# A change to a kernel

A Trainium2 kernel in raw Bass. Each change is traced through the code before it is run; then its result is given, and at the end why.

## The inputs

From the reference program:

~~~python
kernel_name = 'mk_prb_d1_jaxref_r8_7d6433'
~~~

The reference program's inputs, by name, type and shape:

~~~text
L0_attn_x: float32 [8, 512, 128]
L0_attn_W_Q: float32 [128, 128]
L0_attn_W_K: float32 [128, 128]
L0_attn_W_V: float32 [128, 128]
L0_attn_W_O: float32 [128, 128]
L0_ffn_Wg: float32 [8, 128]
L0_ffn_W1: float32 [8, 352, 128]
L0_ffn_W2: float32 [8, 128, 352]
L0_ffn_W3: float32 [8, 352, 128]
~~~

## The kernel

This version passes the check below. Parts that the changes do not touch are left out, as marked.

~~~python
from contextlib import ExitStack
import concourse.bass as bass
# ... lines 3 to 8 stand in the diff
P = 128
B, L, D = 8, 512, 128
H, HD = 16, 8
NT = L // P
TILES = B * NT
E, HID, TOPK = 8, 352, 2
EPS = 1e-5
G = 4
GROUPS = H // G
STEPS = GROUPS * NT
PAIRS = H // 2
TERMS = 6
ROWS = 2 * TERMS * HD
MROWS = 2 * 3
# ... lines 23 to 39 stand in the diff
    for _u in USES:
        if active(_b, _u):
            ORDER[(_b, _u[2], _u[3])] = len(ORDER)
def at(base, slope, d):
    return base + slope * d if not isinstance(d, int) else base + slope * d
def block_kernel(nc, x, w_q, w_k, w_v, w_o, w_g, w1, w2, w3, cos_t, sin_t, out):
    with ExitStack() as ctx:
        def sb(name, shape, dt=F32):
            return ctx.enter_context(nc.sbuf_tensor(name, shape, dt))
        def sem(name):
            return ctx.enter_context(nc.semaphore(name))
        ps = ctx.enter_context(nc.psum_tensor("ps", [P, 8, 512], F32))
        ps_s = ps[:, 0:2, :]
        ps_m = ps[:, 2:6, :]
# ... lines 54 to 61 stand in the diff
        woT = sb("woT", [P, D])
        cos_sb, sin_sb = sb("cos_sb", [P, L]), sb("sin_sb", [P, L])
        ident = sb("ident", [P, P])
        ident_bf = sb("ident_bf", [P, P], BF16)
        w1_sb = sb("w1_sb", [P, E, HID])
        w3_sb = sb("w3_sb", [P, E, HID])
        w2_sb = sb("w2_sb", [P, E, 3, D])
# ... lines 69 to 71 left out
        xn = sb("xn", [P, NT, D])
        xnT = sb("xnT", [P, L])
        v_stage = sb("v_stage", [P, NT, D])
        v_st = [sb(f"v_st{i}", [P, NT, H, 32]) for i in range(2)]
        rope_a, rope_b = sb("rope_a", [P, 2, L]), sb("rope_b", [P, 2, L])
        rest = sb("rest", [P, 2, L])
        parts = sb("parts", [P, 2, 3, L], BF16)
# ... lines 79 to 84 left out
        probs = sb("probs", [P, 8, L])
        ctx_sb = sb("ctx_sb", [P, L])
# ... lines 87 to 102 stand in the diff
        rot_made = sem("rot_made")
        scores_made, probs_made = sem("scores_made"), sem("probs_made")
        pv_done, ctx_copied = sem("pv_done"), sem("ctx_copied")
        max_scores, max_found = sem("max_scores"), sem("max_found")
        max_split, max_rows = sem("max_split"), sem("max_rows")
# ... lines 108 to 119 stand in the diff
        out_dram = out.rearrange("b (t p) d -> b p t d", p=P)
        def wait(eng, semaphore, value):
            if not isinstance(value, int):
                value = eng.to_reg(value)
# ... lines 124 to 150 stand in the diff
            for src, dst in ((w_q, wqT[:]), (w_k, wkT[:]), (w_v, wvg[:, 0:D]), (w_g, wvg[:, D:D + E]), (w_o, woT[:]),
                             (cos_t, cos_sb[:]), (sin_t, sin_sb[:])):
# ... lines 153 to 158 stand in the diff
                sp.dma_start(w2_sb[0:n, :, c, :], w2[h0:h0 + n]).then_inc(ffn_w_loaded, 16)
            def step(b, s, d):
# ... lines 161 to 179 left out
                for u in USES:
                    if u[0] == s and u[2] == "maxT" and active(b, u):
                        grp, n = GROUPS * b + u[3], use_no(b, "maxT", u[3], d)
                        wait(sp, misc_emptied, n + 1)
                        pb = (b + u[3] // GROUPS) % 2
# ... lines 185 to 195 stand in the diff
            pe.wait_ge(consts, 3)
            pe.wait_ge(rot_made, 1)
            def shared(b, u, d):
# ... lines 199 to 219 left out
                                                woT[:], start=True, stop=True)
                elif kind == "xnT":
# ... lines 222 to 227 stand in the diff
                        last = nc.tensor.matmul(ps_misc[:, t * (D + E):(t + 1) * (D + E)],
                                                xnT[:, (t0 + t) * P:(t0 + t + 1) * P], wvg[:], start=True, stop=True)
# ... lines 230 to 233 left out
            def step(b, s, d):
# ... lines 235 to 268 left out
                if 0 <= n < STEPS * B:
# ... lines 270 to 274 left out
                    if pk == 0 and pg == 0:
                        pe.wait_ge(v_placed, at(n // STEPS + 1, 1, d))
                    for j in range(G):
                        last = nc.tensor.matmul(ps_ctx[32 * j:32 * j + 32, :], v_st[pb][:, pk, G * pg + j, :],
                                                probs[:, 4 * (ps_ % 2) + j, :], start=(pk == 0), stop=(pk == NT - 1))
# ... lines 280 to 339 stand in the diff
                kind, rel = u[2], u[3]
                if kind not in ("maxT", "ctxnT", "xnT", "v0", "v1"):
# ... lines 342 to 344 left out
                if kind == "maxT":
                    if GROUPS * b + rel >= 1:
                        act.wait_ge(max_rows, at(32 * (GROUPS * b + rel), 32 * GROUPS, d))
                    nc.scalar.copy(mrow[:], ps_misc.bitcast(BF16)[0:3 * G, 0:L]).then_inc(misc_emptied, 1)
# ... lines 349 to 356 stand in the diff
                    if kind == "v0" and b + rel >= 1:
# ... lines 358 to 365 stand in the diff
                    t0, t1 = (0, NT) if b == -2 else (NT, TILES)
                    act.wait_ge(var_made, b + 3)
                    nc.scalar.activation(root[:, t0:t1], var[:, t0:t1], ACT.Sqrt).then_inc(root_made, 1)
                def exps(j0):
                    for j in (j0, j0 + 1):
                        n = 4 * (STEPS * b + s) + j
                        if j % 4 == 0 and n >= 8:
                            act.wait_ge(pv_done, at(n // 4 - 1, STEPS, d))
                        act.wait_ge(scores_made, at(n + 1, 4 * STEPS, d))
                        nc.scalar.activation(probs[:, n % 8, :], ps_s[:, j % 2, :], ACT.Exp,
                                             scale=float(HD) ** -0.5).then_inc(probs_made, 1)
                if live:
                    exps(0)
                pb, psn = (b, s - 1) if s else (b - 1, STEPS - 1)
                for u in USES:
# ... lines 381 to 428 stand in the diff
            def link(ins, per=None):
                ins.then_inc(dve_seq, 1)
# ... lines 431 to 446 left out
            def statistics(no, t0, t1):
# ... lines 448 to 467 left out
                dve.wait_ge(stat_seq, 3 * no + 3)
            def layer_norm(b, d):
                if b == -2:
                    dve.wait_ge(x_first, 16)
# ... lines 472 to 477 stand in the diff
                                                   mv[:, nt, 0], rstd[:, nt], ALU.subtract, ALU.mult)
                last.then_inc(xn_made, 1)
            def shared(b, u, d):
# ... lines 481 to 485 left out
                if kind == "ctxT":
# ... lines 487 to 490 left out
                    nc.vector.tensor_tensor(
                        ctxn[:, :, g * G * HD:(g + 1) * G * HD].rearrange("p q (j c) -> p q j c", j=G),
                        t4[:, :, :, 0:HD], ctx_r[:].rearrange("p q (j one) -> p q j one", one=1).to_broadcast(
# ... lines 494 to 501 stand in the diff
                    dst = (rope_a if kind in "qk" else rope_b)[:, 0 if kind[0] == "q" else 1, :]
                    nc.vector.tensor_tensor(dst, ps_misc[:], (cos_sb if kind in "qk" else sin_sb)[:],
                                            ALU.mult).then_inc(misc_emptied, 1)
            def step(b, s, d):
                g, kb = s // NT, s % NT
                grp = GROUPS * b + g + 2
                if 0 <= grp < GROUPS * B:
                    if kb == 0 and grp >= 2:
                        dve.wait_ge(max_split, at(grp - 1, GROUPS, d))
                    for half in (0, 1):
                        m = 2 * (NT * grp + kb) + half
                        dve.wait_ge(max_scores, at(m + 1, 2 * STEPS, d))
                        nc.vector.tensor_reduce(negm[:, g % 2, 2 * half:2 * half + 2, kb],
                                                ps_m[:, 2 * half:2 * half + 2, :], axis=AX.X, op=ALU.max,
                                                negate=True).then_inc(max_found, 1)
                if s == 0 and b == -1:
                    dve.wait_ge(x_rest, 16 * (B - 1))
# ... lines 519 to 590 stand in the diff
            def then(ins):
                made[0] += 1
                ins.then_inc(pool_seq, 1)
                pool.wait_ge(pool_seq, made[0])
# ... lines 595 to 598 left out
            for i in (0, 1):
                then(nc.gpsimd.memset(k_st[i][:], 0.0))
                for hh, base, sign in ((0, 2, -1), (1, -3, 1)):
                    v = k_st[i][ROWS:P, hh:H:2, :]
# ... lines 603 to 612 stand in the diff
                for ss in range(STEPS):
                    if ss % NT == 0 and 0 <= GROUPS * bb + ss // NT + 1 < GROUPS * B:
# ... lines 615 to 623 left out
            def step(b, s, d):
# ... lines 625 to 638 left out
                if s == 1 and 0 <= b + 1 < B:
# ... lines 640 to 643 left out
                    for t in range(NT):
                        last = nc.gpsimd.tensor_copy(v_st[(b + 1) % 2][:, t, :, 0:HD],
# ... lines 646 to 653 stand in the diff
                        wait(pool, terms_written, at(2 * TERMS * 16 * (b + 2), 2 * TERMS * 16, d))
                    i = 0
                    for qk, kind in ((0, "qrot"), (1, "krot")):
# ... lines 657 to 663 left out
                        if qk == 0:
# ... lines 665 to 682 stand in the diff
    import concourse.bacc as bacc
# ... lines 684 to 702 left out
~~~

## The check

Each version is built for the chip and then run in the instruction-level simulator with its race detector on. The run must end, and the outputs must be finite and agree with the reference within bounds. A version can fail by a data race, a semaphore race, a deadlock, NaN or inf, wrong values, a read of memory that it has not written, or a refusal by the build. The simulator fills memory that was never written with NaN and refuses most reads of bytes that still belong to an earlier tile. The race detector takes semaphore waits and drains, with what follows from them, as order. Queue order serves between TensorE's matmuls and transposes, except in the row-tile case below; on another engine it does not order a compute instruction's write after an earlier compute instruction's read, whatever the distance. It also counts as data races, when nothing orders them, two engines on one PSUM bank and 32-partition quadrant, reads included; two matmuls from different row tiles of one tiling mode into one bank and quadrant; and two Pool instructions in which different Q7 cores both read or both write the same 16 partitions, the cores being counted from each operand's start partition. A wait on an engine's compute instruction covers its earlier compute instructions. Most reads of SBUF or PSUM bytes last written under another tensor's name are refused, padding included.

## Change 1, to the kernel above

~~~diff
--- before.py
+++ after.py
@@ -3,6 +3,7 @@
 from concourse import mybir
 F32 = mybir.dt.float32
 BF16 = mybir.dt.bfloat16
+I32 = mybir.dt.int32
 ALU = mybir.AluOpType
 ACT = mybir.ActivationFunctionType
 AX = mybir.AxisListType
@@ -23,17 +24,25 @@
 Q_TERMS = [0, 1, 2, 0, 1, 0]
 K_TERMS = [0, 0, 0, 1, 1, 2]
 CH = [(0, 128), (128, 128), (256, 96)]
+XT = (TOPK * TILES * P + E * (P - 1)) // P
+XT += -XT % 4
+ROW = D + 1
 USES = [
     (1, "A", "maxT", 1), (2, "A", "ctxT", -1), (3, "A", "ctxnT", -1), (4, "A", "out", -1),
     (5, "A", "maxT", 2), (6, "A", "ctxT", 0), (7, "A", "xnT", 2),
     (8, "A", "v0", 2), (8, "B", "v1", 2), (9, "A", "maxT", 3), (10, "A", "ctxT", 1), (10, "B", "q", 2),
     (11, "A", "qrot", 2), (11, "B", "k", 2), (12, "A", "krot", 2), (13, "A", "maxT", 4), (14, "A", "ctxT", 2),
 ]
-PREP = ("xnT", "v0", "v1", "q", "qrot", "k", "krot")
+PER_BATCH = len(USES)
+ROUTE = B - 3
+USES.append((15, "A", "count", 0))
+EXPERTS_AT = 8
 def active(b, use):
     _, _, kind, rel = use
     if kind in ("maxT", "ctxT"):
         return 0 <= GROUPS * b + rel < GROUPS * B
+    if kind == "count":
+        return b == ROUTE
     return 0 <= b + rel < B
 ORDER = {}
 for _b in range(-2, B + 1):
@@ -54,8 +63,8 @@
         ps_ctx = ps[:, 6, :]
         ps_misc = ps[:, 7, :]
         x_sb = sb("x_sb", [P, TILES, D])
-        xnT_all = sb("xnT_all", [P, TILES * P])
-        logits = sb("logits", [P, TILES, E])
+        rows = sb("rows", [P, TILES, ROW])
+        logits = sb("logits", [P, E, TILES])
         wqT, wkT = sb("wqT", [P, D]), sb("wkT", [P, D])
         wqr, wkr = sb("wqr", [P, D]), sb("wkr", [P, D])
         wvg = sb("wvg", [P, D + E])
@@ -87,16 +96,42 @@
         ctx_r = sb("ctx_r", [P, NT, G])
         ctxn = sb("ctxn", [P, NT, D])
         ctxnT = sb("ctxnT", [P, L])
-        r_e = sb("r_e", [P, TILES, E])
-        r_s = sb("r_s", [P, TILES, E])
-        r_rank = sb("r_rank", [P, TILES, E])
-        r_cmp = sb("r_cmp", [P, TILES, E])
-        r_one = sb("r_one", [P, TILES])
-        cw = sb("cw", [P, TILES, E])
-        xcur = [sb(f"xcur{i}", [P, P]) for i in range(2)]
-        gate = [sb(f"gate{i}", [P, HID]) for i in range(2)]
-        hid = [sb(f"hid{i}", [P, HID]) for i in range(2)]
-        hidT = [sb(f"hidT{i}", [P, 3, P]) for i in range(2)]
+        r_e, r_s, r_eq = sb("r_e", [P, E, TILES]), sb("r_s", [P, E, TILES]), sb("r_eq", [P, E, TILES])
+        r_first, r_second = sb("r_first", [P, E, TILES]), sb("r_second", [P, E, TILES])
+        r_top = sb("r_top", [P, 2, TILES])
+        r_at = sb("r_at", [P, TILES])
+        r_sum = sb("r_sum", [P, TILES])
+        r_w = sb("r_w", [P, 2, TILES])
+        r_mask = sb("r_mask", [P, E, TILES], BF16)
+        r_cum = sb("r_cum", [P, E, TILES])
+        r_zero = sb("r_zero", [P, E * TILES])
+        cum_e = sb("cum_e", [P, E + 1])
+        n_e, tl_e, tinc_e, off_e = (sb(n, [P, E]) for n in ("n_e", "tl_e", "tinc_e", "off_e"))
+        r_cmp = sb("r_cmp", [P, E, TILES])
+        ex_cmp = sb("ex_cmp", [1, XT, E - 1])
+        ex_f = sb("ex_f", [1, XT])
+        ex_i = sb("ex_i", [1, XT], I32)
+        slot_f, slot = sb("slot_f", [P, 2, TILES]), sb("slot", [P, 2, TILES], I32)
+        io_i = sb("io_i", [P, XT], I32)
+        io_e = sb("io_e", [P, E])
+        io_n = sb("io_n", [P, TILES])
+        io_x = sb("io_x", [P, XT])
+        dest = sb("dest", [P, TILES], I32)
+        before = sb("before", [P, P], BF16)
+        ones_bf = sb("ones_bf", [P, P], BF16)
+        blank = sb("blank", [P, 8, ROW])
+        xt = [sb(f"xt{i}", [P, ROW]) for i in range(4)]
+        xT = [xn[:, i, :] for i in range(2)]
+        gate = [rest[:].rearrange("p k l -> p (k l)")[:, HID * i:HID * (i + 1)] for i in range(2)]
+        flat = parts[:].rearrange("p k t l -> p (k t l)").bitcast(F32)
+        hid = [flat[:, HID * i:HID * (i + 1)] for i in range(2)]
+        hidT = [flat[:, 2 * HID + 3 * P * i:2 * HID + 3 * P * (i + 1)].rearrange("p (c n) -> p c n", c=3)
+                for i in range(2)]
+        y_sb = [v_stage[:, i, :] for i in range(4)]
+        y_to = [sb(f"y_to{i}", [P, 1], I32) for i in range(4)]
+        y_in = [a[:].rearrange("p k (t d) -> p k t d", t=NT) for a in (rope_a, rope_b)]
+        slots = nc.dram_tensor("slots", (XT * P, ROW), F32).ap()
+        results = nc.dram_tensor("results", (2 * TILES * P + 8 * P, D), F32).ap()
         q_dram = nc.dram_tensor("q_terms", (2, 2, TERMS, HD * H, L), BF16).ap()
         x_first, x_rest, w_loaded, ffn_w_loaded = sem("x_first"), sem("x_rest"), sem("w_loaded"), sem("ffn_w_loaded")
         consts = sem("consts")
@@ -108,12 +143,19 @@
         misc_filled, misc_emptied = sem("misc_filled"), sem("misc_emptied")
         xn_made, v_placed, parts_made = sem("xn_made"), sem("v_placed"), sem("parts_made")
         terms_written, stacks_loaded = sem("terms_written"), sem("stacks_loaded")
-        xnT_kept = sem("xnT_kept")
-        dve_seq, pool_seq, stat_seq = sem("dve_seq"), sem("pool_seq"), sem("stat_seq")
+        rows_kept = sem("rows_kept")
+        dve_seq, pool_seq, stat_seq, r_seq = sem("dve_seq"), sem("pool_seq"), sem("stat_seq"), sem("r_seq")
         var_made, root_made = sem("var_made"), sem("root_made")
-        r_exp, r_shift, cw_made = sem("r_exp"), sem("r_shift"), sem("cw_made")
-        xcur_made, ab_made, gate_made, hid_made = sem("xcur_made"), sem("ab_made"), sem("gate_made"), sem("hid_made")
-        hT_made, hidT_made, y_made, y_added = sem("hT_made"), sem("hidT_made"), sem("y_made"), sem("y_added")
+        blank_made, iotas_made, slots_blank = sem("blank_made"), sem("iotas_made"), sem("slots_blank")
+        r_shift, r_exp, r_chosen, routed = sem("r_shift"), sem("r_exp"), sem("r_chosen"), sem("routed")
+        first_sent, second_sent, dest_moved = sem("first_sent"), sem("second_sent"), sem("dest_moved")
+        xt_loaded = [sem(f"xt_loaded{i}") for i in range(4)]
+        y_sent = [sem(f"y_sent{i}") for i in range(4)]
+        xT_made, xT_copied, up_done = sem("xT_made"), sem("xT_copied"), sem("up_done")
+        gate_made, hid_made = sem("gate_made"), sem("hid_made")
+        hT_made, hidT_copied, y_made, y_copied = sem("hT_made"), sem("hidT_copied"), sem("y_made"), sem("y_copied")
+        y_loaded = [sem(f"y_loaded{i}") for i in range(2)]
+        combined = sem("combined")
         stored = sem("stored")
         block = ctx.enter_context(nc.Block())
         x_dram = x.rearrange("b (t p) d -> b p t d", p=P)
@@ -124,27 +166,35 @@
                 eng.wait_ge(x_first, 16)
             eng.wait_ge(semaphore, value)
         def use_no(b, kind, rel, d):
-            return at(ORDER[(b, kind, rel)], len(USES), d)
+            return at(ORDER[(b, kind, rel)], PER_BATCH, d)
         def uses(b, s, slot):
             return [u for u in USES if u[0] == s and u[1] == slot and active(b, u)]
-        def pipeline(eng, step):
+        def pipeline(eng, step, experts):
             for b in (-2, -1):
                 for s in range(STEPS):
                     step(b, s, 0)
             for s in range(5):
                 step(0, s, 0)
-            with eng.Fori(0, (B - 2) // 2) as it:
+            with eng.Fori(0, (ROUTE - 1) // 2) as it:
                 for u in (0, 1):
                     for s in range(5, STEPS):
                         step(u, s, it * 2)
                     for s in range(5):
                         step(u + 1, s, it * 2)
-            for s in range(5, STEPS):
-                step(B - 2, s, 0)
-            for s in range(STEPS):
-                step(B - 1, s, 0)
+            for b in range(ROUTE - 1, B):
+                for s in range(5 if b == ROUTE - 1 else 0, STEPS):
+                    step(b, s, 0)
+                    if (b, s) == (B - 1, EXPERTS_AT):
+                        experts()
             for s in range(5):
                 step(B, s, 0)
+        def expert_loop(eng, tile, drain):
+            for j in range(4):
+                tile(j, 0)
+            with eng.Fori(1, XT // 4) as it:
+                for j in range(4):
+                    tile(j, it * 4)
+            drain()
         @block.sync
         def _(sp):
             sp.dma_start(x_sb[:, 0:NT, :], x_dram[0]).then_inc(x_first, 16)
@@ -153,6 +203,10 @@
                 sp.dma_start(dst, src).then_inc(w_loaded, 16)
             for b in range(1, B):
                 sp.dma_start(x_sb[:, NT * b:NT * (b + 1), :], x_dram[b]).then_inc(x_rest, 16)
+            wait(sp, blank_made, 1)
+            for j in range(0, XT, 8):
+                sp.dma_start(slots[j * P:(j + 8) * P].rearrange("(t p) n -> p t n", p=P), blank[:]
+                             ).then_inc(slots_blank, 16)
             sp.dma_start(w1_sb[:], w1).then_inc(ffn_w_loaded, 16)
             sp.dma_start(w3_sb[:], w3).then_inc(ffn_w_loaded, 16)
             for c, (h0, n) in enumerate(CH):
@@ -185,11 +239,36 @@
                         for pr in range(G // 2):
                             sp.dma_start(q_st[pb][ROWS:ROWS + MROWS, 2 * (u[3] % GROUPS) + pr, :],
                                          mrow[MROWS * pr:MROWS * (pr + 1), :]).then_inc(max_rows, 16)
-            pipeline(sp, step)
-            for b in range(B):
-                wait(sp, y_added, E * NT * (b + 1))
-                sp.dma_start(out_dram[b], x_sb[:, NT * b:NT * (b + 1), :]).then_inc(stored, 16)
-            wait(sp, stored, 16 * B)
+                if (b, s) == (B - 1, EXPERTS_AT + 1):
+                    for r in range(4):
+                        wait(sp, y_sent[r], 16 * XT // 4)
+                    load_results(0)
+                    load_results(1)
+                c = STEPS * (b - B + 1) + s - EXPERTS_AT - 2
+                if 0 <= c < B:
+                    wait(sp, combined, c + 1)
+                    if c + 2 < B:
+                        load_results(c + 2)
+                    if c < B - 1:
+                        sp.dma_start(out_dram[c], x_sb[:, NT * c:NT * (c + 1), :]).then_inc(stored, 16)
+            def load_results(c):
+                for k in (0, 1):
+                    src = results[(k * TILES + NT * c) * P:(k * TILES + NT * (c + 1)) * P]
+                    sp.dma_start(y_in[c % 2][:, k], src.rearrange("(t p) d -> p t d", p=P)
+                                 ).then_inc(y_loaded[c % 2], 16)
+            def experts():
+                wait(sp, second_sent, 16 * TILES)
+                def tile(j, d):
+                    if not (isinstance(d, int) and j < 4):
+                        wait(sp, xT_copied, d + (j - 3))
+                    r = j % 4
+                    sp.dma_start(xt[r][:], slots[bass.ds((d + j) * P, P), :]).then_inc(xt_loaded[r], 16)
+                expert_loop(sp, tile, lambda: None)
+            pipeline(sp, step, experts)
+            wait(sp, misc_emptied, len(ORDER))
+            c = B - 1
+            sp.dma_start(out_dram[c], x_sb[:, NT * c:NT * (c + 1), :]).then_inc(stored, 16)
+            sp.wait_ge(stored, 16 * B)
         @block.tensor
         def _(pe):
             pe.wait_ge(w_loaded, 7 * 16)
@@ -222,6 +301,11 @@
                     pe.wait_ge(xn_made, at(b + rel + 1, 1, d))
                     for t in range(NT):
                         last = nc.tensor.transpose(ps_misc[:, t * P:(t + 1) * P], xn[:, t, :], ident[:])
+                elif kind == "count":
+                    pe.wait_ge(r_chosen, 1)
+                    m = r_mask[:].rearrange("p e t -> p (e t)")
+                    nc.tensor.matmul(ps_misc[:, 0:E * TILES], before[:], m, start=True, stop=True)
+                    last = nc.tensor.matmul(ps_misc[:, E * TILES:2 * E * TILES], ones_bf[:], m, start=True, stop=True)
                 elif kind in ("v0", "v1"):
                     t0 = 2 * int(kind[1])
                     for t in (0, 1):
@@ -280,60 +364,70 @@
                     last.then_inc(pv_done, 1)
                 for u in uses(b, s, "B"):
                     shared(b, u, d)
-            pipeline(pe, step)
-            pe.wait_ge(ffn_w_loaded, 5 * 16)
-            pe.wait_ge(misc_emptied, len(ORDER))
-            pe.wait_ge(probs_made, 4 * STEPS * B)
-            pe.wait_ge(max_found, 2 * STEPS * B)
-            pe.wait_ge(ctx_copied, GROUPS * B)
-            def up(n, e, u, d):
-                if e == 0:
-                    pe.wait_ge(xcur_made, n // E + 1 if isinstance(d, int) else d + (u + 1))
-                if not (isinstance(d, int) and n < 2):
-                    pe.wait_ge(hid_made, (n - 1) if isinstance(d, int) else E * d + (E * u + e - 1))
-                for w, k in ((w1_sb, 0), (w3_sb, 1)):
-                    last = nc.tensor.matmul(ps[:, 2 * (e % 2) + k, 0:HID], xcur[u][:], w[:, e, :],
-                                            start=True, stop=True)
-                last.then_inc(ab_made, 1)
-            def down(n):
-                c, d = n
-                e = c % E
-                v = c if d is None else E * d + c
-                pe.wait_ge(hid_made, v + 1)
-                if not (d is None and c < 2):
-                    pe.wait_ge(hidT_made, v - 1)
-                for i, (h0, m) in enumerate(CH):
-                    last = nc.tensor.transpose(ps[0:m, 4 + e % 2, i * P:(i + 1) * P], hid[e % 2][:, h0:h0 + m],
-                                               ident[:])
-                last.then_inc(hT_made, 1)
-            def down2(n):
-                c, d = n
-                e = c % E
-                v = c if d is None else E * d + c
-                pe.wait_ge(hidT_made, v + 1)
-                if not (d is None and c < 2):
-                    pe.wait_ge(y_added, v - 1)
-                for i, (h0, m) in enumerate(CH):
-                    last = nc.tensor.matmul(ps[:, 6 + e % 2, 0:D], hidT[e % 2][0:m, i, :], w2_sb[0:m, e, i, :],
-                                            start=(i == 0), stop=(i == 2))
-                last.then_inc(y_made, 1)
-            def tile(u, d, first):
-                for e in range(E):
-                    c = E * u + e
-                    n = (c, None) if d is None else (c, d)
-                    up(c, e, u % 2, 0 if d is None else d)
-                    if not (first and c < 1):
-                        down((c - 1, d))
-                    if not (first and c < 2):
-                        down2((c - 2, d))
-            tile(0, None, True)
-            tile(1, None, False)
-            with pe.Fori(1, TILES // 2) as it:
-                tile(0, it * 2, False)
-                tile(1, it * 2, False)
-            down((E * TILES - 1, None))
-            down2((E * TILES - 2, None))
-            down2((E * TILES - 1, None))
+            def experts():
+                pe.wait_ge(ffn_w_loaded, 5 * 16)
+                pe.wait_ge(routed, 1)
+                pe.wait_ge(misc_emptied, ORDER[(B - 1, "ctxT", 0)] + 1)
+                pe.wait_ge(probs_made, 4 * (STEPS * (B - 1) + EXPERTS_AT + 1))
+                pe.wait_ge(max_found, 2 * STEPS * B)
+                pe.wait_ge(ctx_copied, GROUPS * (B - 1) + 2)
+                def expert_of(j, d):
+                    ap = ex_i[0:1, j:j + 1] if isinstance(d, int) else ex_i[0:1, bass.ds(d + j, 1)]
+                    return pe.value_load(ap, min_val=0, max_val=E - 1)
+                def turn(j, d):
+                    pe.wait_ge(xt_loaded[j % 4], 16 * (j // 4 + 1) if isinstance(d, int) else d * 4 + 16 * (j // 4 + 1))
+                    if not (isinstance(d, int) and j < 1):
+                        pe.wait_ge(xT_copied, d + j)
+                    nc.tensor.transpose(ps[:, 7, 0:P], xt[j % 4][:, 0:D], ident[:]).then_inc(xT_made, 1)
+                def up(j, d):
+                    e = expert_of(j, d)
+                    pe.wait_ge(xT_copied, d + (j + 1))
+                    if not (isinstance(d, int) and j < 2):
+                        pe.wait_ge(hid_made, d + (j - 1))
+                    for k, w in enumerate((w1_sb, w3_sb)):
+                        last = nc.tensor.matmul(ps[:, 2 * (j % 2) + k, 0:HID], xT[j % 2],
+                                                w[:, bass.ds(e, 1), :].rearrange("p a n -> p (a n)"),
+                                                start=True, stop=True)
+                    last.then_inc(up_done, 1)
+                def turn_hidden(j, d):
+                    pe.wait_ge(hid_made, d + (j + 1))
+                    if not (isinstance(d, int) and j < 2):
+                        pe.wait_ge(hidT_copied, 2 * d + 2 * (j - 1))
+                    for i, (h0, m) in enumerate(CH):
+                        last = nc.tensor.transpose(ps[0:m, 4 + j % 2, i * P:(i + 1) * P], hid[j % 2][:, h0:h0 + m],
+                                                   ident[:])
+                    last.then_inc(hT_made, 1)
+                def down(j, d):
+                    e = expert_of(j, d)
+                    pe.wait_ge(hidT_copied, 2 * d + 2 * (j + 1))
+                    if not (isinstance(d, int) and j < 1):
+                        pe.wait_ge(y_copied, d + j)
+                    for i, (h0, m) in enumerate(CH):
+                        last = nc.tensor.matmul(ps[:, 6, 0:D], hidT[j % 2][0:m, i, :],
+                                                w2_sb[0:m, bass.ds(e, 1), i, :].rearrange("p a n -> p (a n)"),
+                                                start=(i == 0), stop=(i == 2))
+                    last.then_inc(y_made, 1)
+                def tile(j, d):
+                    up(j, d)
+                    if not (isinstance(d, int) and j < 2):
+                        down(j - 2, d)
+                    if not (isinstance(d, int) and j + d == XT - 1):
+                        turn(j + 1, d)
+                    if not (isinstance(d, int) and j < 1):
+                        turn_hidden(j - 1, d)
+                turn(0, 0)
+                for j in range(4):
+                    tile(j, 0)
+                with pe.Fori(1, XT // 4 - 1) as it:
+                    for j in range(4):
+                        tile(j, it * 4)
+                for j in range(XT - 4, XT):
+                    tile(j, 0)
+                down(XT - 2, 0)
+                turn_hidden(XT - 1, 0)
+                down(XT - 1, 0)
+                pe.wait_ge(y_copied, XT)
+            pipeline(pe, step, experts)
         @block.scalar
         def _(act):
             def shared(b, u, d):
@@ -349,8 +443,6 @@
                 elif kind == "ctxnT":
                     nc.scalar.copy(ctxnT[:], ps_misc[:]).then_inc(misc_emptied, 1)
                 elif kind == "xnT":
-                    if b + rel >= 1:
-                        act.wait_ge(xnT_kept, at(b + rel, 1, d))
                     nc.scalar.copy(xnT[:], ps_misc[:]).then_inc(misc_emptied, 1)
                 else:
                     t0 = 2 * int(kind[1])
@@ -358,8 +450,8 @@
                         act.wait_ge(v_placed, at(b + rel, 1, d))
                     both = ps_misc[:, 0:2 * (D + E)].rearrange("p (t n) -> p t n", t=2)
                     nc.scalar.copy(v_stage[:, t0:t0 + 2, :], both[:, :, 0:D])
-                    nc.scalar.copy(logits[:, bass.ds(at(NT * (b + rel) + t0, NT, d), 2), :],
-                                   both[:, :, D:D + E]).then_inc(misc_emptied, 1)
+                    nc.scalar.copy(logits[:, :, bass.ds(at(NT * (b + rel) + t0, NT, d), 2)],
+                                   both[:, :, D:D + E].rearrange("p t e -> p e t")).then_inc(misc_emptied, 1)
             def step(b, s, d):
                 live = 0 <= b < B
                 if b < 0 and s == 0:
@@ -381,48 +473,44 @@
                     if (u[0], u[1]) == (psn, "B") and s and active(b, u):
                         shared(b, u, d)
                 n = STEPS * b + s - 1
-                if n >= NT and n % NT == 0 and n // NT <= GROUPS * B:
-                    grp = n // NT - 1
-                    act.wait_ge(pv_done, at(n, STEPS, d))
-                    if grp >= 1:
-                        key = (grp - 1) - GROUPS * b
-                        act.wait_ge(misc_filled, ctx_use(grp - 1, b, d) + 1)
-                    nc.scalar.copy(ctx_sb[:], ps_ctx[:]).then_inc(ctx_copied, 1)
+                if n >= NT and n % NT == 0 and n // NT <= GROUPS * B and (b, s) != (B - 1, EXPERTS_AT + 1):
+                    copy_context(n // NT - 1, b, d)
                 if live:
                     exps(2)
                 for u in uses(b, s, "A"):
                     shared(b, u, d)
+                if (b, s) == (B - 1, EXPERTS_AT):
+                    copy_context(GROUPS * b + 1, b, d)
+                if (b, s) == (ROUTE, 11):
+                    act.wait_ge(r_shift, 1)
+                    nc.scalar.activation(r_e[:], r_s[:], ACT.Exp).then_inc(r_exp, 1)
+            def copy_context(grp, b, d):
+                act.wait_ge(pv_done, at(NT * (grp + 1), STEPS, d))
+                if grp >= 1:
+                    act.wait_ge(misc_filled, ctx_use(grp - 1, b, d) + 1)
+                nc.scalar.copy(ctx_sb[:], ps_ctx[:]).then_inc(ctx_copied, 1)
             def ctx_use(grp, b, d):
                 for (bb, kind, rel), n in ORDER.items():
                     if kind == "ctxT" and GROUPS * bb + rel == grp:
-                        return at(n, len(USES), d)
-            pipeline(act, step)
-            act.wait_ge(r_shift, 1)
-            nc.scalar.activation(r_e[:], r_s[:], ACT.Exp).then_inc(r_exp, 1)
-            def pair(c, d):
-                e = c % E
-                v = c if d is None else E * d + c
-                act.wait_ge(ab_made, v + 1)
-                if not (d is None and c < 2):
-                    act.wait_ge(hid_made, v - 1)
-                nc.scalar.activation(gate[e % 2][:], ps[:, 2 * (e % 2), 0:HID], ACT.Silu).then_inc(gate_made, 1)
-                if d is None and c < 1:
-                    return
-                back(c - 1, d)
-            def back(c, d):
-                v = c if d is None else E * d + c
-                e = c % E
-                act.wait_ge(hT_made, v + 1)
-                if not (d is None and c < 2):
-                    act.wait_ge(y_made, v - 1)
-                nc.scalar.copy(hidT[e % 2][:, 0:2, :], ps[:, 4 + e % 2, 0:2 * P].rearrange("p (c n) -> p c n", c=2))
-                nc.scalar.copy(hidT[e % 2][0:96, 2, :], ps[0:96, 4 + e % 2, 2 * P:3 * P]).then_inc(hidT_made, 1)
-            for c in range(2 * E):
-                pair(c, None)
-            with act.Fori(1, TILES // 2) as it:
-                for c in range(2 * E):
-                    pair(c, it * 2)
-            back(E * TILES - 1, None)
+                        return at(n, PER_BATCH, d)
+            def experts():
+                def back(j, d):
+                    act.wait_ge(hT_made, d + (j + 1))
+                    if not (isinstance(d, int) and j < 2):
+                        act.wait_ge(y_made, d + (j - 1))
+                    nc.scalar.copy(hidT[j % 2][:, 0:2, :],
+                                   ps[:, 4 + j % 2, 0:2 * P].rearrange("p (c n) -> p c n", c=2))
+                    nc.scalar.copy(hidT[j % 2][0:CH[2][1], 2, :],
+                                   ps[0:CH[2][1], 4 + j % 2, 2 * P:3 * P]).then_inc(hidT_copied, 2)
+                def tile(j, d):
+                    act.wait_ge(up_done, d + (j + 1))
+                    if not (isinstance(d, int) and j < 2):
+                        act.wait_ge(hid_made, d + (j - 1))
+                    nc.scalar.activation(gate[j % 2], ps[:, 2 * (j % 2), 0:HID], ACT.Silu).then_inc(gate_made, 1)
+                    if not (isinstance(d, int) and j < 1):
+                        back(j - 1, d)
+                expert_loop(act, tile, lambda: back(XT - 1, 0))
+            pipeline(act, step, experts)
         @block.vector
         def _(dve):
             count = [0]
@@ -472,6 +560,7 @@
                     statistics(0, 0, NT)
                 if b + 2 >= 1:
                     dve.wait_ge(misc_filled, use_no(b - 1, "xnT", 2, d) + 1)
+                    dve.wait_ge(rows_kept, at(b + 2, 1, d))
                 for t in range(NT):
                     nt = bass.ds(at(NT * (b + 2) + t, NT, d), 1)
                     last = nc.vector.tensor_scalar(xn[:, t, :], x_sb[:, nt, :].rearrange("p a n -> p (a n)"),
@@ -494,8 +583,12 @@
                             [P, NT, G, HD]), ALU.mult).then_inc(misc_emptied, 1)
                 elif kind == "out":
                     sl = x_sb[:, bass.ds(at(NT * (b + rel), NT, d), NT), :]
+                    if b + rel == B - 1:
+                        dve.wait_ge(combined, B)
                     nc.vector.tensor_tensor(sl, ps_misc.rearrange("p (t n) -> p t n", t=NT), sl,
                                             ALU.add).then_inc(misc_emptied, 1)
+                elif kind == "count":
+                    place()
                 else:
                     if kind == "q" and b + rel >= 1:
                         dve.wait_ge(parts_made, at(b + rel, 1, d))
@@ -519,72 +612,135 @@
                     statistics(1, NT, TILES)
                 if s == 5 and 0 <= b + 2 < B:
                     layer_norm(b, d)
-                for slot in "AB":
-                    for u in uses(b, s, slot):
+                if (b, s) == (ROUTE, 10):
+                    shift_logits()
+                if (b, s) == (ROUTE, 12):
+                    scores()
+                if b == ROUTE and s in (13, 14):
+                    choose(s - 13)
+                for slot_ in "AB":
+                    for u in uses(b, s, slot_):
                         shared(b, u, d)
-            pipeline(dve, step)
-            chain = [tot]
+                if (b, s) == (ROUTE + 1, 0):
+                    place_rows()
+                c = STEPS * (b - B + 1) + s - EXPERTS_AT - 2
+                if 0 <= c < B:
+                    combine(c)
+            chain = [0]
             def then(ins):
                 chain[0] += 1
-                ins.then_inc(dve_seq, 1)
-                dve.wait_ge(dve_seq, chain[0])
-            def over(a, n=E):
-                return a.rearrange("p (t one) -> p t one", one=1).to_broadcast([P, TILES, n])
-            dve.wait_ge(misc_emptied, len(ORDER))
-            then(nc.vector.tensor_reduce(r_one[:], logits[:], axis=AX.X, op=ALU.max))
-            nc.vector.tensor_tensor(r_s[:], logits[:], over(r_one[:]), ALU.subtract).then_inc(r_shift, 1)
-            dve.wait_ge(r_exp, 1)
-            then(nc.vector.tensor_reduce(r_one[:], r_e[:], axis=AX.X, op=ALU.add))
-            then(nc.vector.reciprocal(r_one[:], r_one[:]))
-            then(nc.vector.tensor_tensor(r_s[:], r_e[:], over(r_one[:]), ALU.mult))
-            then(nc.vector.memset(r_rank[:], 0.0))
-            for j in range(E):
-                col = r_s[:, :, j:j + 1]
-                if j + 1 < E:
-                    nc.vector.tensor_tensor(r_cmp[:, :, j + 1:E], col.to_broadcast([P, TILES, E - j - 1]),
-                                            r_s[:, :, j + 1:E], ALU.is_ge)
-                then(nc.vector.tensor_tensor(r_cmp[:, :, 0:j + 1], col.to_broadcast([P, TILES, j + 1]),
-                                             r_s[:, :, 0:j + 1], ALU.is_gt))
-                then(nc.vector.tensor_tensor(r_rank[:], r_rank[:], r_cmp[:], ALU.add))
-            then(nc.vector.tensor_scalar(r_cmp[:], r_rank[:], float(TOPK), None, ALU.is_lt))
-            then(nc.vector.tensor_tensor(r_cmp[:], r_cmp[:], r_s[:], ALU.mult))
-            then(nc.vector.tensor_reduce(r_one[:], r_cmp[:], axis=AX.X, op=ALU.add))
-            then(nc.vector.tensor_scalar(r_one[:], r_one[:], 1e-20, None, ALU.add))
-            then(nc.vector.reciprocal(r_one[:], r_one[:]))
-            then(nc.vector.tensor_tensor(cw[:], r_cmp[:], over(r_one[:]), ALU.mult))
-            def pair(c, d, t_reg, t_off):
-                e = c % E
-                v = c if d is None else E * d + c
-                dve.wait_ge(gate_made, v + 1)
-                if not (d is None and c < 2):
-                    dve.wait_ge(hT_made, v - 1)
-                nc.vector.tensor_tensor(hid[e % 2][:], gate[e % 2][:], ps[:, 2 * (e % 2) + 1, 0:HID],
-                                        ALU.mult).then_inc(hid_made, 1)
-                if d is None and c < 2:
-                    return
-                add(c - 2, d)
-            def add(c, d):
-                e = c % E
-                v = c if d is None else E * d + c
-                dve.wait_ge(y_made, v + 1)
-                if not (d is None and c == 0):
-                    dve.wait_ge(y_added, v)
-                if d is None:
-                    t = c // E
-                    xs, w = x_sb[:, t, :], cw[:, t, e:e + 1]
+                ins.then_inc(r_seq, 1)
+                dve.wait_ge(r_seq, chain[0])
+            def by_tile(a):
+                return a.rearrange("p e t -> p t e")
+            def over_e(a, n=E):
+                return a.rearrange("p (one t) -> p one t", one=1).to_broadcast([P, n, TILES])
+            def over_t(a):
+                return a.rearrange("p (e one) -> p e one", one=1).to_broadcast([P, E, TILES])
+            def shift_logits():
+                dve.wait_ge(misc_emptied, ORDER[(ROUTE, "v1", 2)] + 1)
+                then(nc.vector.tensor_reduce(r_sum[:], by_tile(logits[:]), axis=AX.X, op=ALU.max))
+                nc.vector.tensor_tensor(r_s[:], logits[:], over_e(r_sum[:]), ALU.subtract).then_inc(r_shift, 1)
+            def scores():
+                dve.wait_ge(r_exp, 1)
+                then(nc.vector.tensor_reduce(r_sum[:], by_tile(r_e[:]), axis=AX.X, op=ALU.add))
+                then(nc.vector.reciprocal(r_sum[:], r_sum[:]))
+                then(nc.vector.tensor_tensor(r_s[:], r_e[:], over_e(r_sum[:]), ALU.mult))
+            def choose(k):
+                if k == 0:
+                    dve.wait_ge(iotas_made, 1)
+                one_hot = (r_first, r_second)[k]
+                then(nc.vector.tensor_reduce(r_top[:, k, :], by_tile(r_s[:]), axis=AX.X, op=ALU.max))
+                then(nc.vector.tensor_tensor(r_eq[:], r_s[:], over_e(r_top[:, k, :]), ALU.is_equal))
+                then(nc.vector.tensor_tensor(r_eq[:], r_eq[:], over_t(io_e[:]), ALU.mult))
+                then(nc.vector.tensor_reduce(r_at[:], by_tile(r_eq[:]), axis=AX.X, op=ALU.min))
+                then(nc.vector.tensor_tensor(one_hot[:], over_t(io_e[:]), over_e(r_at[:]), ALU.is_equal))
+                if k == 0:
+                    then(nc.vector.scalar_tensor_tensor(r_s[:], r_first[:], -4.0, r_s[:], op0=ALU.mult, op1=ALU.add))
                 else:
-                    t = d + c // E if c >= 0 else d - 1
-                    xs = x_sb[:, bass.ds(t, 1), :].rearrange("p a n -> p (a n)")
-                    w = cw[:, bass.ds(t, 1), e:e + 1].rearrange("p a n -> p (a n)")
-                nc.vector.scalar_tensor_tensor(xs, ps[:, 6 + e % 2, 0:D], w, xs,
-                                               op0=ALU.mult, op1=ALU.add).then_inc(y_added, 1)
-            for c in range(2 * E):
-                pair(c, None, None, None)
-            with dve.Fori(1, TILES // 2) as it:
-                for c in range(2 * E):
-                    pair(c, it * 2, None, None)
-            add(E * TILES - 2, None)
-            add(E * TILES - 1, None)
+                    nc.vector.tensor_tensor(r_mask[:], r_first[:], r_second[:], ALU.add).then_inc(r_chosen, 1)
+            def place():
+                total = ps_misc[:, E * TILES:2 * E * TILES]
+                flat = r_cum[:].rearrange("p e t -> p (e t)")
+                then(nc.vector.tensor_tensor_scan(flat, total, r_zero[:], 0.0, ALU.add, ALU.add))
+                then(nc.vector.tensor_copy(cum_e[:, 1:E + 1], r_cum[:, :, TILES - 1]))
+                then(nc.vector.tensor_tensor(flat, flat, total, ALU.subtract))
+                nc.vector.tensor_tensor(flat, flat, ps_misc[:, 0:E * TILES], ALU.add).then_inc(misc_emptied, 1)
+            def place_rows():
+                then(nc.vector.tensor_tensor(n_e[:], cum_e[:, 1:E + 1], cum_e[:, 0:E], ALU.subtract))
+                then(nc.vector.tensor_tensor(r_cmp[:], over_t(n_e[:]), over_e(io_n[:]), ALU.is_gt))
+                then(nc.vector.tensor_reduce(tl_e[:], r_cmp[:], axis=AX.X, op=ALU.add))
+                then(nc.vector.tensor_tensor_scan(tinc_e[:], tl_e[:], r_zero[:, 0:E], 0.0, ALU.add, ALU.add))
+                then(nc.vector.tensor_tensor(off_e[:], tinc_e[:], tl_e[:], ALU.subtract))
+                then(nc.vector.scalar_tensor_tensor(off_e[:], off_e[:], float(P), cum_e[:, 0:E], op0=ALU.mult,
+                                                    op1=ALU.subtract))
+                dve.wait_ge(misc_emptied, ORDER[(ROUTE, "count", 0)] + 1)
+                then(nc.vector.tensor_tensor(r_cum[:], r_cum[:], over_t(off_e[:]), ALU.add))
+                for k, one_hot in ((0, r_first), (1, r_second)):
+                    then(nc.vector.tensor_tensor(r_cmp[:], one_hot[:], r_cum[:], ALU.mult))
+                    then(nc.vector.tensor_reduce(slot_f[:, k, :], by_tile(r_cmp[:]), axis=AX.X, op=ALU.add))
+                then(nc.vector.tensor_copy(slot[:], slot_f[:]))
+                then(nc.vector.tensor_tensor(
+                    ex_cmp[:], io_x[0:1, :].rearrange("p (x one) -> p x one", one=1).to_broadcast([1, XT, E - 1]),
+                    tinc_e[0:1, 0:E - 1].rearrange("p (one e) -> p one e", one=1).to_broadcast([1, XT, E - 1]),
+                    ALU.is_ge))
+                then(nc.vector.tensor_reduce(ex_f[:], ex_cmp[:], axis=AX.X, op=ALU.add))
+                nc.vector.tensor_copy(ex_i[:], ex_f[:]).then_inc(routed, 1)
+                then(nc.vector.tensor_tensor(r_sum[:], r_top[:, 0, :], r_top[:, 1, :], ALU.add))
+                then(nc.vector.tensor_scalar(r_sum[:], r_sum[:], 1e-20, None, ALU.add))
+                then(nc.vector.reciprocal(r_sum[:], r_sum[:]))
+                for k in (0, 1):
+                    then(nc.vector.tensor_tensor(r_w[:, k, :], r_top[:, k, :], r_sum[:], ALU.mult))
+            def combine(c):
+                dve.wait_ge(y_loaded[c % 2], 32 * (c // 2 + 1))
+                dve.wait_ge(misc_emptied, ORDER[(B - 1, "out", -1)] + 1)
+                for k in (0, 1):
+                    for t in range(NT):
+                        sl = x_sb[:, NT * c + t, :]
+                        last = nc.vector.scalar_tensor_tensor(sl, y_in[c % 2][:, k, t, :],
+                                                              r_w[:, k, NT * c + t:NT * c + t + 1], sl,
+                                                              op0=ALU.mult, op1=ALU.add)
+                    if k == 0:
+                        then(last)
+                last.then_inc(combined, 1)
+            def experts():
+                def copy_xT(j, d):
+                    dve.wait_ge(xT_made, d + (j + 1))
+                    if not (isinstance(d, int) and j < 4):
+                        dve.wait_ge(y_sent[j % 4], d * 4 + 16 * (j // 4))
+                    nc.vector.tensor_copy(y_to[j % 4][:], xt[j % 4][:, D:D + 1].bitcast(I32))
+                    if not (isinstance(d, int) and j < 2):
+                        dve.wait_ge(up_done, d + (j - 1))
+                    nc.vector.tensor_copy(xT[j % 2], ps[:, 7, 0:P]).then_inc(xT_copied, 1)
+                def copy_y(j, d):
+                    dve.wait_ge(y_made, d + (j + 1))
+                    if not (isinstance(d, int) and j < 4):
+                        dve.wait_ge(y_sent[j % 4], d * 4 + 16 * (j // 4))
+                    nc.vector.tensor_copy(y_sb[j % 4], ps[:, 6, 0:D]).then_inc(y_copied, 1)
+                def tile(j, d):
+                    if not (isinstance(d, int) and j < 2):
+                        copy_y(j - 2, d)
+                    if not (isinstance(d, int) and j + d == XT - 1):
+                        copy_xT(j + 1, d)
+                    dve.wait_ge(gate_made, d + (j + 1))
+                    if not (isinstance(d, int) and j < 2):
+                        dve.wait_ge(hT_made, d + (j - 1))
+                    nc.vector.tensor_tensor(hid[j % 2], gate[j % 2], ps[:, 2 * (j % 2) + 1, 0:HID],
+                                            ALU.mult).then_inc(hid_made, 1)
+                copy_xT(0, 0)
+                for j in range(4):
+                    tile(j, 0)
+                with dve.Fori(1, XT // 4 - 1) as it:
+                    for j in range(4):
+                        tile(j, it * 4)
+                for j in range(XT - 4, XT):
+                    tile(j, 0)
+                copy_y(XT - 2, 0)
+                copy_y(XT - 1, 0)
+            nc.vector.memset(r_zero[:], 0.0)
+            nc.vector.memset(ones_bf[:], 1.0)
+            then(nc.vector.memset(cum_e[:, 0:1], 0.0))
+            pipeline(dve, step, experts)
         @block.gpsimd
         def _(pool):
             made = [0]
@@ -603,10 +759,25 @@
                     then(nc.gpsimd.memset(v, 1.0))
                     then(nc.gpsimd.affine_select(out=v, in_=v, compare_op=ALU.is_ge, fill=0.0, base=base,
                                                  pattern=[[0, PAIRS], [0, L]], channel_multiplier=sign))
+            then(nc.gpsimd.memset(before[:], 1.0))
+            then(nc.gpsimd.affine_select(out=before[:], in_=before[:], compare_op=ALU.is_gt, fill=0.0, base=0,
+                                         pattern=[[1, P]], channel_multiplier=-1))
             pool.wait_ge(consts, 2)
             for i in (0, 1):
                 last = nc.gpsimd.memset(v_st[i][:, :, :, HD:HD + 1], 1.0)
             last.then_inc(consts, 1)
+            for n, base, step_, mult, dst in ((E, -E, 1, 0, io_e), (TILES, 0, P, 0, io_n), (XT, 0, 1, 0, io_x)):
+                then(nc.gpsimd.iota(io_i[:, 0:n], pattern=[[step_, n]], base=base, channel_multiplier=mult))
+                then(nc.gpsimd.tensor_copy(dst[:], io_i[:, 0:n]))
+            then(nc.gpsimd.iota(dest[:], pattern=[[P, TILES]], base=0, channel_multiplier=1))
+            then(nc.gpsimd.tensor_copy(rows[:, :, D].bitcast(I32), dest[:]))
+            then(nc.gpsimd.memset(blank[:], 0.0))
+            then(nc.gpsimd.iota(blank[:, :, D].bitcast(I32), pattern=[[P, 8]], base=2 * TILES * P,
+                                channel_multiplier=1))
+            nc.gpsimd.memset(io_i[:], 0).then_inc(iotas_made, 1)
+            pool.wait_ge(iotas_made, 1)
+            nc.gpsimd.tensor_copy(io_i[:], io_i[:]).then_inc(blank_made, 1)
+            SENDS = STEPS + EXPERTS_AT
             M_LINKS, S_LINKS = 3, 5
             seq_at, tot = {}, made[0]
             for bb in range(-2, B + 1):
@@ -646,8 +817,12 @@
                                                      v_stage[:, t, :].rearrange("p (h c) -> p h c", h=H))
                     last.then_inc(v_placed, 1)
                 if s == 8 and 0 <= b + 2 < B:
-                    wait(pool, misc_emptied, use_no(b, "xnT", 2, d) + 1)
-                    nc.gpsimd.tensor_copy(xnT_all[:, bass.ds(at(L * (b + 2), L, d), L)], xnT[:]).then_inc(xnT_kept, 1)
+                    wait(pool, xn_made, at(b + 3, 1, d))
+                    nc.gpsimd.tensor_copy(rows[:, bass.ds(at(NT * (b + 2), NT, d), NT), 0:D],
+                                          xn[:]).then_inc(rows_kept, 1)
+                i = STEPS * (b - ROUTE - 1) + s - 1
+                if 0 <= i < SENDS:
+                    send(i)
                 if s == 12 and 0 <= b + 2 < B:
                     base = seq_at[("s", b)]
                     if b + 2 >= 1:
@@ -665,18 +840,30 @@
                             link(last, base, i + 5, d)
                         i += 5
                     last.then_inc(parts_made, 1)
-            pipeline(pool, step)
-            wait(pool, xnT_kept, B)
-            def stage(u, d):
-                if d is not None:
-                    wait(pool, ab_made, E * (d - 1 + u))
-                src = xnT_all[:, bass.ds((u if d is None else d + u) * P, P)]
-                nc.gpsimd.tensor_copy(xcur[u][:], src).then_inc(xcur_made, 1)
-            stage(0, None)
-            stage(1, None)
-            with pool.Fori(1, TILES // 2) as it:
-                stage(0, it * 2)
-                stage(1, it * 2)
+            def send(i):
+                per = -(-2 * TILES // SENDS)
+                for n in range(i * per, min((i + 1) * per, 2 * TILES)):
+                    k, t = n // TILES, n % TILES
+                    if n == 0:
+                        pool.wait_ge(routed, 1)
+                        pool.wait_ge(slots_blank, 16 * (XT // 8))
+                        pool.wait_ge(rows_kept, B)
+                    if n == TILES:
+                        pool.wait_ge(first_sent, 16 * TILES)
+                        nc.gpsimd.iota(rows[:, :, D].bitcast(I32), pattern=[[P, TILES]], base=TILES * P,
+                                       channel_multiplier=1).then_inc(dest_moved, 1)
+                        pool.wait_ge(dest_moved, 1)
+                    nc.gpsimd.indirect_dma_start(
+                        out=slots, out_offset=bass.IndirectOffsetOnAxis(ap=slot[:, k, t:t + 1], axis=0),
+                        in_=rows[:, t, :], in_offset=None).then_inc((first_sent, second_sent)[k], 16)
+            def experts():
+                def tile(j, d):
+                    wait(pool, y_copied, d + (j + 1))
+                    nc.gpsimd.indirect_dma_start(
+                        out=results, out_offset=bass.IndirectOffsetOnAxis(ap=y_to[j % 4][:], axis=0),
+                        in_=y_sb[j % 4], in_offset=None).then_inc(y_sent[j % 4], 16)
+                expert_loop(pool, tile, lambda: None)
+            pipeline(pool, step, experts)
 INS = ["x", "w_q", "w_k", "w_v", "w_o", "w_g", "w1", "w2", "w3", "cos_t", "sin_t"]
 def kernel(L0_attn_x, L0_attn_W_Q, L0_attn_W_K, L0_attn_W_V, L0_attn_W_O, L0_ffn_Wg, L0_ffn_W1, L0_ffn_W2, L0_ffn_W3):
     import numpy as np
~~~

### Trace

1. Hunks in order.
 - Constants: XT, ROW = 129, PER_BATCH = 17, ROUTE = 5, a "count" use at step 15, EXPERTS_AT = 8.
 - Buffers: `rows` replaces `xnT_all`; routing tables go expert-major; `gate`, `hid`, `hidT`, `xT`, `y_sb`, `y_in` become views of `rest`, `parts`, `xn`, `v_stage`, `rope_a/b`; DRAM `slots` and `results` appear.
 - Semaphores are renewed; `pipeline` now unrolls b = 4..7 and calls `experts()` after step (7,8).
 - SP: blanks `slots`, loads `xt`, loads results, stores.
 - PE: count matmuls and the expert pipeline on banks 0-7.
 - ACT: transposed logits, early `copy_context`, Silu and hidT copies.
 - DVE: routing, combine, expert copies.
 - Pool: iotas, `rows`, scatters.

2. Sizes. 2·32·128 + 8·127 = 9208; 9208//128 = 71, rounded to XT = 72. That bounds the tiles, since the sum of ceil(n_e/128) times 128 is at most 9208. 72/8 = 9 blanking DMAs match `16 * (XT // 8)` = 144. The `Fori(0, 2)` runs b = 0..3 and the first five steps of 4; the tail starts at (4,5). "count" is active only at b = 5, outside the loop, so slope 17 holds inside it, and later ORDER entries are constants with d = 0.

3. Routing values. `io_e` is -8..-1, so the min of `r_eq*io_e` is the lowest matching expert. `before[k,m]` is 1 for m-k > 0, so matmul one counts earlier partitions and matmul two totals. Does the second `start=True` in bank 7 harm the first? The Trainium skill's PSUM page says the bits are cleared, not the data, and neither group accumulates further. The scan, minus `total`, plus the first half, gives a global rank; adding `off_e` = 128·tile start − `cum_e` gives the slot. `ex_f` counts e with x ≥ tinc_e, at most 7. Integers stay below 2^24.

4. DVE hazards in routing. Is any write after an earlier read left to queue order? `choose`, `place` and `place_rows` go through `then`, except the `r_mask` add, the last add in `place` and the `ex_i` copy. `r_sum` is read by the r_shift subtract, and rewritten after `dve.wait_ge(r_exp, 1)`, which follows r_shift on ACT. The last add in `place` is covered by `dve.wait_ge(misc_emptied, ORDER[(ROUTE, "count", 0)] + 1)`. `cum_e[:,0:1]`, `r_zero` and `ones_bf` are set before the pipeline, with a `then` after them. Closed.

5. Waits around routing. DVE (5,10) waits for v1, which ACT empties at (5,9). ACT exponentiates at the end of (5,11) and DVE needs it at (5,12). PE's count at 15 needs r_chosen from DVE at 14. All point backward.

6. Sends. per = ceil(64/24) = 3; i = 0 falls at (6,1), the last n = 63 at i = 21, which is (7,6), before experts. `routed` is made at DVE (6,0). Destinations are rewritten at n = 32 only after `first_sent` 512. `rows` is read after `rows_kept` 8. Blank rows carry 8192 + 128·(j%8) + p, unique within one tile. Tiles j and j+8 share them, but tile j+4's copy_y waits for `y_sent[j%4]`, so the scatters are ordered.

7. Boundary state. PE waits probs_made 4·(112+9) = 484, all exps through (7,8). max_found 256: groups 30 and 31 are reduced at s = 0..7. ctx_copied 30 comes from `copy_context(GROUPS * b + 1)`, which waits pv_done 120 (steps through (7,7)). The line computing PE's PV index is left out. If PV lags one step, 119 is issued in PE step (7,8) and bank 6 has no open group. ACT at step 121 needs pv_done 120 anyway, which fits that lag. maxT 3 comes at s = 9, so misc_emptied for ctxT 0 is the last earlier use.

8. Expert pipeline, first trips. PE: turn0, up0 (xT_copied 1), turn1; DVE copy_xT1, hid0 (gate 1). PE up1, turn2, turn_hidden0 (hid 1). ACT back0 after gate1 (hT 1). PE up2 (hid ≥ 1), down0 (hidT 2), turn3, turn_hidden1. DVE copy_y0, copy_xT3, hid2. down1 in tile 3 needs y_copied 1. No cycle.
 Tile 4 (d = 4, j = 0): turn at j+1 = 1 waits xt_loaded[1] 32. SP's load of tile 5 waits xT_copied 2, made earlier. copy_y(-2) is tile 2 and waits y_sent[2] ≥ 16-16 = 0.
 Last: PE and DVE loop tiles 4..67 and unroll 68..71; ACT, SP and Pool loop 4..71. Counts meet at 72, and 16·72//4 = 288 per y_sent.

9. Buffer reuse in that loop. gate waits hid_made j-1; hid waits hT_made j-1; hidT waits y_made j-1; xT waits up_done j-1; up banks 0-3 wait hid_made j-1; banks 4-5 wait hidT_copied; bank 6 y_copied; bank 7 xT_copied. `y_to` is read from `xt` before the xT copy, whose increment covers it, so SP's reload is ordered. Each xt_loaded and y_sent has one DMA in flight.

10. `then_inc(hidT_copied, 2)`: is a compute increment of 2 legal? The waits use 2·(j+1) and 2·(j-1) and agree. The Trainium skill's overview says compute semaphores increment by 1, without stating that 2 is refused. It stays a small build risk.

11. Aliases. Could old users of `rest`, `parts`, `rope`, `v_stage` or `xn` still run? Batch 7's rope preparation ends at (5,12), and SP's terms and stack loads for batch 7 presumably follow parts_made (those lines are left out). PE's PV for batch 7 waits v_placed 8. xT's first write follows xT_made, behind second_sent and so rows_kept 8. Sizes: hid 704 + hidT 768 = 1472 of 1536 words; gate 704 of 1024. Names stay those of the same tensors.

12. After experts, `pe.wait_ge(y_copied, XT)` covers DVE's hid reads and, through them, gate; scores may retake bank 0. SP's step (7,9) waits for all y_sent, then loads. combine(0) is at (7,10), combine(7) at (8,1); "out" of batch 7 at (8,4) waits combined 8. Loads of c+2 follow combined c+1. The final store follows the last misc_emptied.

13. Space. Removed: 16384 + 14976 = 31360 B. Added: 36836 B, so growth is 5476 B per partition. Visible tensors come to about 160580 B; k_st (32768) and q_st (probably 16384) are inferred from indices, giving about 209.7 KB against roughly 208 KiB = 212992. The remaining statistics and max buffers are left out, so the total cannot be formed. It is close, and a second build risk.

14. Operands. Pool touches no PSUM; DVE takes one PSUM input per instruction; `ex_i` is loaded by PE after `routed`; dynamic `bass.ds(e, 1)` slices stay within E = 8.

15. Weighing. No printed line shows a race, a deadlock or a wrong count. The riskiest new access is the reuse of banks 0-7 at (7,8), closed on entry by the probs_made, max_found and ctx_copied waits and on exit by `y_copied, XT`. What remains is a build refusal over space or the increment of 2. The forecast is a pass.

Verdict before the run: it passes the check (chance of passing: 69 in 100).

### Result

The version passed the check.

## Why change 1 passed

A near version deadlocked:

~~~text
DeadlockException: Deadlock detected!
simulate(): machine quiescent with 17 timeline(s) still parked — deadlock:
  The program has branches, so an instruction said to be still to come may never run.
  Core 0: PE is stuck at I-1933 (Ma
~~~

From that version to this one (the hunks that bear on the fault; 9 others are left out):

~~~diff
--- before.py
+++ after.py
@@ -35,6 +35,7 @@
 ]
 PER_BATCH = len(USES)
-COUNT = (7, "B", "count", 0)
-USES.insert(9, COUNT)
+ROUTE = B - 3
+USES.append((15, "A", "count", 0))
+EXPERTS_AT = 8
 def active(b, use):
     _, _, kind, rel = use
@@ -42,5 +43,5 @@
         return 0 <= GROUPS * b + rel < GROUPS * B
     if kind == "count":
-        return b == B - 2
+        return b == ROUTE
     return 0 <= b + rel < B
 ORDER = {}
@@ -175,5 +176,5 @@
             for s in range(5):
                 step(0, s, 0)
-            with eng.Fori(0, (B - 2) // 2) as it:
+            with eng.Fori(0, (ROUTE - 1) // 2) as it:
                 for u in (0, 1):
                     for s in range(5, STEPS):
@@ -181,11 +182,9 @@
                     for s in range(5):
                         step(u + 1, s, it * 2)
-            for s in range(5, STEPS):
-                step(B - 2, s, 0)
-            for s in range(5):
-                step(B - 1, s, 0)
-            experts()
-            for s in range(5, STEPS):
-                step(B - 1, s, 0)
+            for b in range(ROUTE - 1, B):
+                for s in range(5 if b == ROUTE - 1 else 0, STEPS):
+                    step(b, s, 0)
+                    if (b, s) == (B - 1, EXPERTS_AT):
+                        experts()
             for s in range(5):
                 step(B, s, 0)
@@ -480,7 +480,7 @@
                 for u in uses(b, s, "A"):
                     shared(b, u, d)
-                if (b, s) == (B - 1, 4):
-                    copy_context(GROUPS * b, b, d)
-                if (b, s) == (B - 2, 1):
+                if (b, s) == (B - 1, EXPERTS_AT):
+                    copy_context(GROUPS * b + 1, b, d)
+                if (b, s) == (ROUTE, 11):
                     act.wait_ge(r_shift, 1)
                     nc.scalar.activation(r_e[:], r_s[:], ACT.Exp).then_inc(r_exp, 1)
@@ -613,17 +613,18 @@
                 if s == 5 and 0 <= b + 2 < B:
                     layer_norm(b, d)
-                if b == B - 2 and s == 0:
+                if (b, s) == (ROUTE, 10):
                     shift_logits()
-                if b == B - 2 and s == 2:
+                if (b, s) == (ROUTE, 12):
                     scores()
-                if b == B - 2 and s in (3, 4):
-                    choose(s - 3)
+                if b == ROUTE and s in (13, 14):
+                    choose(s - 13)
                 for slot_ in "AB":
                     for u in uses(b, s, slot_):
                         shared(b, u, d)
-                if b == B - 2 and s == 8:
+                if (b, s) == (ROUTE + 1, 0):
                     place_rows()
-                if b == B - 1 and s >= 8:
-                    combine(s - 8)
+                c = STEPS * (b - B + 1) + s - EXPERTS_AT - 2
+                if 0 <= c < B:
+                    combine(c)
             chain = [0]
             def then(ins):
~~~

The easiest place to break is a step test on a literal batch number. Each engine's `step` is Python that writes code. Inside `Fori` the batch is only `step(u, s, it * 2)` or `step(u + 1, s, it * 2)`, so `b` is 0, 1 or 2 and a test such as `(b, s) == (ROUTE, 10)` cannot match there. `eng.Fori(0, (ROUTE - 1) // 2)` makes two trips and stops at batch 4, step 4; the tail `range(ROUTE - 1, B)` writes all of batch 5 with literal numbers. So `shift_logits`, the `ACT.Exp` for `r_exp`, `scores`, `choose` and the count matmuls are all emitted.

The near version looped `(B - 2) // 2`, three trips, up to batch 6, step 4, and its tail began at batch 6, step 5. Its `shift_logits`, exp, `scores` and `choose` stood at batch 6, steps 0 to 4, which only the loop covered with `b` = 2, so none was written. Its count use, at batch 6 step 7, was in the tail, and `pe.wait_ge(r_chosen, 1)` had no increment. The truncated message shows PE stuck; that its instruction is the first count matmul is likely, not printed. The deciding rule comes from the code: a wait needs an increment that was actually emitted.

On a chip. No chip run of this version is shown, and a pass in the simulator leaves that open.

The trace in hindsight. The forecast was right. Step 2 held the deciding fact: the loop ends after the first five steps of batch 4, the tail starts at (4,5), and "count" falls outside the loop. It used this for use numbers only; step 5 then checked that the routing waits point backward, without saying that steps 10 to 14 of batch 5 are emitted because the tail writes them literally. Step 15 named the bank reuse as the riskiest place instead. The pass settles the build doubts of step 10 (the increment of 2) and step 13 (space). Step 7's PV lag, step 11's stack loads and step 13's total rested on left-out lines.

To carry over. When one-off work is hung on tests of a literal batch and step in a kernel whose steps are also emitted inside a runtime loop, list which (batch, step) pairs are written outside the loop, and check that every increment of that one-off work that a wait needs lies among them.
